# A change to a kernel

A Trainium2 kernel in raw Bass. Each change is traced through the code before it is run; then its result is given, and at the end why.

## The inputs

From the reference program:

~~~python
kernel_name = 'mk_macaron_d1_jaxref_r8_2db1e5'
~~~

The reference program's inputs, by name, type and shape:

~~~text
L0_attn_x: float32 [2, 1024, 128]
L0_attn_w_in: float32 [128, 128]
L0_attn_b_in: float32 [128]
L0_attn_a: float32 [128]
L0_attn_b: float32 [128]
L0_attn_w_out: float32 [128, 128]
L0_attn_b_out: float32 [128]
L0_ffn_Wqkv: float32 [6, 128, 3072]
L0_ffn_q_scale: float32 [6, 64]
L0_ffn_k_scale: float32 [6, 64]
L0_ffn_Wo: float32 [6, 1024, 128]
L0_ffn_ln_g: float32 [6, 128]
L0_ffn_ln_b: float32 [6, 128]
L0_ffn_W1: float32 [6, 128, 682]
L0_ffn_b1: float32 [6, 682]
L0_ffn_W2: float32 [6, 341, 128]
L0_ffn_b2: float32 [6, 128]
~~~

## The kernel

This version passes the check below. Parts that the changes do not touch are left out, as marked.

~~~python
from contextlib import ExitStack
import numpy as np
import concourse.bass as bass
from concourse import mybir
F32 = mybir.dt.float32
BF16 = mybir.dt.bfloat16
I32 = mybir.dt.int32
ALU = mybir.AluOpType
ACT = mybir.ActivationFunctionType
AX = mybir.AxisListType.X
P = 128
DEPTH, HEADS, DH, WIN = 6, 16, 64, 32
BATCH, SEQ = 2, 1024
INNER = HEADS * DH
PAIRS = HEADS // 2
POS = SEQ // P
TILES = BATCH * POS
LAYERS = 2 * DEPTH
N = DEPTH * TILES
T = LAYERS * TILES
SLOTS = BATCH * (POS + 1)
FH = P * 4 * 2 // 3
FC = (FH + 2) // 3
QK_SCALE = 8.0
NEG = -1.0e30
RAW_G = DEPTH * 6
RAW_B, RAW_C = RAW_G + DEPTH, RAW_G + 2 * DEPTH
RAW = RAW_C + 3
NORM_EPS2 = 1e-24
RSQ_A, RSQ_B, RSQ_C = 1.87616674, -1.25120934, 0.37504339
WARM = 4
L_X, L_QKV, L_S, L_SM, L_AV, L_WO, L_F, L_F2 = 0, 1, 2, 3, 4, 4, 5, 6
M_X, M_ST, M_NORM, M_T, M_IN, M_OUT, M_Z = 7, 8, 9, 10, 11, 12, 13
FRONT = 6
UNROLL = 2
MID, MID_END = N - TILES + M_X - 1, N + M_Z
PREPARE = 3
X_NEXT = 4
GROUPS = ((0, 1), (1, X_NEXT), (X_NEXT, 10), (10, TILES))
OUT = T - TILES + L_F2 + 1
def macaron(nc, x_in, w_in, w_out, b_out, w_qkv, q_scale, k_scale, w_o,
            w_1, w_2, b_2, c_cols, c_rope, c_mask, c_ident, out):
    with ExitStack() as ctx:
        def sb(name, shape, dt=F32):
            return ctx.enter_context(nc.sbuf_tensor(name, [P] + shape, dt))
        def sem(name):
            return ctx.enter_context(nc.semaphore(name))
        Z = sb("Z", [SLOTS * P])
        rot = sb("rot", [2 * INNER])
        swp = sb("swp", [2 * INNER])
        xb = sb("xb", [TILES, P])
        sq = sb("sq", [2 * INNER])
        kT = sb("kT", [PAIRS, WIN + 2 * P])
        qT = sb("qT", [PAIRS, P])
        prob = sb("prob", [PAIRS, 2, 2 * WIN])
        pT = sb("pT", [PAIRS, P])
        oT = sb("oT", [PAIRS, P])
        va = sb("va", [2, INNER])
        vb = sb("vb", [INNER])
        wq = sb("wq", [2, 3 * INNER])
        wo = sb("wo", [2 * PAIRS * P])
        tab = sb("tab", [2 * 4 * POS * DH])
        rope = sb("rope", [4 * POS * DH])
        scl = sb("scl", [DEPTH + 1, 4, DH])
        w1 = sb("w1", [DEPTH * 2 * FH])
        w2 = sb("w2", [DEPTH * 3 * P])
        mask = sb("mask", [2 * 512], BF16)
        idf = sb("idf", [P])
        idb = sb("idb", [P], BF16)
        xsT = sb("xsT", [2, 1 + P])
        xs2 = sb("xs2", [P])
        xn = sb("xn", [P])
        xnT = sb("xnT", [P])
        fg = sb("fg", [3, P])
        hT = sb("hT", [3, P])
        rn = sb("rn", [2 * HEADS])
        rt = sb("rt", [2 * HEADS])
        rg = sb("rg", [2 * HEADS])
        ru = sb("ru", [2 * HEADS])
        mx = sb("mx", [HEADS])
# ... lines 81 to 93 left out
        mst = sb("mst", [2, 6])
        mmv = sb("mmv", [2, 2, 2])
        mrs = sb("mrs", [2, 2])
        mx_n = sb("mx_n", [P])
        mx_t = sb("mx_t", [P])
        mbh = sb("mbh", [P])
        ys = sb("ys", [2, P])
        winT = sb("winT", [P])
        woutT = sb("woutT", [P])
        boB = sb("boB", [P])
        proj = ctx.enter_context(nc.psum_tensor("proj", [P, 2, 512], F32))
        sps = ctx.enter_context(nc.psum_tensor("sps", [P, 2, 512], F32))
        tps = ctx.enter_context(nc.psum_tensor("tps", [P, PAIRS, P], F32))
        ops = ctx.enter_context(nc.psum_tensor("ops", [P, 2, 512], F32))
        d_id = sem("d_id")
        d_x = [sem(f"d_x{n}") for n in range(3)]
        d_tab = [sem(f"d_tab{n}") for n in range(2)]
        d_mask = sem("d_mask")
        d_cols, d_mlp, d_late = sem("d_cols"), sem("d_mlp"), sem("d_late")
        d_wq0, d_wq, d_wo = sem("d_wq0"), sem("d_wq"), sem("d_wo")
        d_xs2 = sem("d_xs2")
        d_vb = sem("d_vb")
        d_out = sem("d_out")
        c_zero, c_zero2 = sem("c_zero"), sem("c_zero2")
        s_idb, s_mask = sem("s_idb"), sem("s_mask")
        c_kf, c_scl = sem("c_kf"), sem("c_scl")
        c_sig = sem("c_sig")
        n_st, n_ag, n_eps, n_pow = sem("n_st"), sem("n_ag"), sem("n_eps"), sem("n_pow")
        m_x1, m_st, m_ag, m_ve, m_rs, m_xn = [sem(n) for n in ("m_x1", "m_st", "m_ag", "m_ve", "m_rs", "m_xn")]
        m_xT, m_bh, m_y, m_bo = [sem(n) for n in ("m_xT", "m_bh", "m_y", "m_bo")]
        m_x2, m_st2, m_ag2, m_ve2, m_rs2, m_z = [sem(n) for n in ("m_x2", "m_st2", "m_ag2", "m_ve2", "m_rs2", "m_z")]
        f_out = sem("f_out")
        p_xT, p_qT, p_kT, p_S, p_pT = sem("p_xT"), sem("p_qT"), sem("p_kT"), sem("p_S"), sem("p_pT")
        p_qkv = [sem(f"p_qkv{c}") for c in range(4)]
        p_v = [sem(f"p_v{c}") for c in range(2)]
        p_f = [sem(f"p_f{c}") for c in range(2)]
        p_O, p_wo, p_xnT, p_f2 = [sem(n) for n in ("p_O", "p_wo", "p_xnT", "p_f2")]
        a_xT, a_qT, a_kT, a_pT, a_oT = [sem(n) for n in ("a_xT", "a_qT", "a_kT", "a_pT", "a_oT")]
        a_sq = [sem(f"a_sq{c}") for c in range(4)]
        a_v = [sem(f"a_v{c}") for c in range(2)]
        a_car = sem("a_car")
        a_exp, a_xn, a_xnT, a_gelu = [sem(n) for n in ("a_exp", "a_xn", "a_xnT", "a_gelu")]
        v_bn, v_mv, v_ve, v_nb = [sem(n) for n in ("v_bn", "v_mv", "v_ve", "v_nb")]
        v_ab = [sem(f"v_ab{c}") for c in range(4)]
        v_red = [sem(f"v_red{g}") for g in range(2)]
        v_rs = sem("v_rs")
        v_mx, v_sub, v_sum, v_rec = [sem(n) for n in ("v_mx", "v_sub", "v_sum", "v_rec")]
        v_z1, v_h, v_z = [sem(n) for n in ("v_z1", "v_h", "v_z")]
        g_add, g_nm = [[sem(f"{n}{g}") for g in range(2)] for n in ("g_add", "g_nm")]
        g_tab0, g_tab, g_rstd, g_nrm = sem("g_tab0"), sem("g_tab"), sem("g_rstd"), sem("g_nrm")
        RS_STEPS = 12
        block = ctx.enter_context(nc.Block())
        class Step:
            def __init__(self, eng, reg, s, memo, ffn=None):
                self.eng, self.reg, self.s, self.memo, self.ffn = eng, reg, s, memo, ffn
            def on(self, lag):
                return self.reg is not None or 0 <= self.s - lag < T
            def mid(self, lag):
                if self.reg is not None or not 0 <= self.s - lag - (N - TILES) < TILES:
                    return None
                return self.s - lag - (N - TILES)
            def wait_mid(self, sm, lag):
                if self.reg is None:
                    t = min(self.s - lag - (N - TILES), TILES - 1)
                    if t >= 0:
                        self.eng.wait_ge(sm, t + 1)
            def val(self, key, f):
                if key not in self.memo:
                    self.memo[key] = self.eng.snap(f())
                return self.memo[key]
            def tile(self, lag):
                if self.reg is None:
                    return self.s - lag
                return self.reg + (self.s - lag)
            def parity(self, lag):
                return (self.s - lag) % 2
            def wait(self, sm, lag, per=1, base=0):
                if self.reg is None:
                    u = min(self.s - lag, T - 1)
                    if u < 0:
                        return
                    self.eng.wait_ge(sm, (u + 1) * per + base)
                elif per == 1:
                    self.eng.wait_ge(sm, self.count(lag, base))
                else:
                    c = (self.s - lag + 1) * per + base
                    self.eng.wait_ge(sm, self.val(("w", per, c), lambda: self.reg * per + c))
            def count(self, lag, base=0):
                c = self.s - lag + 1 + base
                return self.val(("w", c), lambda: self.reg + c)
            def wait_pair(self, sms, lag, per):
                if self.reg is None:
                    u = min(self.s - lag, T - 1)
                    if u >= 0:
                        self.eng.wait_ge(sms[u % 2], (u // 2 + 1) * per)
                else:
                    c = (self.s - lag) // 2 * per + per
                    self.eng.wait_ge(sms[(self.s - lag) % 2],
                                     self.val(("w", per // 2, c), lambda: self.reg * (per // 2) + c))
            def wait_even(self, sm, lag):
                if self.reg is None:
                    u = self.s - lag
                    if u >= 0:
                        self.eng.wait_ge(sm, u // 2 + 1)
                else:
                    c = (self.s - lag) // 2 + 1
                    self.eng.wait_ge(sm, self.val(("even", c), lambda: self.reg // 2 + c))
            def wait_within(self, sm, lag, per, n):
                c = (self.s - lag) * per + n
                if self.reg is None:
                    self.eng.wait_ge(sm, c)
                else:
                    self.eng.wait_ge(sm, self.val(("w", per, c), lambda: self.reg * per + c))
            def off(self, name, lag, f):
                if self.reg is None:
                    return f(self.tile(lag))
                return self.val((name, self.s - lag), lambda: f(self.tile(lag)))
            def slot(self, lag, back=0, part=0):
                return self.off(("slot", back, part), lag,
                                lambda u: (u % TILES + (u // POS) % 2 + 1 - back) * P + part)
            def layer(self, lag, width):
                return self.off(("layer", width), lag, lambda u: ((u // TILES) % DEPTH) * width)
            def layer_parity(self, lag, width):
                return self.off(("lp", width), lag, lambda u: ((u // TILES) % 2) * width)
        def unrolled(eng, step, first, end, between=None):
            for s in range(first, end):
                step(Step(eng, None, s, {}))
                if between is not None:
                    between(s)
        def looped(eng, step, first, end, layer=None):
            odd = first % 2
            assert (end - first) % UNROLL == 0
            with eng.Fori(first - odd, end - odd, UNROLL) as i:
                memo = {}
                for j in range(UNROLL):
                    step(Step(eng, i, odd + j, memo, layer))
        def pipeline(eng, step, between=None, mid_end=MID_END, end=T, last=T + L_F2):
            unrolled(eng, step, 0, FRONT, between)
            unrolled(eng, step, FRONT, last)
        def pipeline_by_layer(eng, step, between=None):
# ... lines 234 to 244 left out
            unrolled(eng, step, at, T + L_F2)
        def heads(ap):
            return ap.rearrange("p (h d) -> p h d", d=DH)
        def halves(ap):
            return ap.rearrange("p (h a d) -> p h a d", a=2, d=DH // 2)
        def tiles3(ap):
            return ap.rearrange("p (t d) -> p t d", d=P)
        CHUNKS = PAIRS
        WQ = 3 * INNER // CHUNKS
        Q_CHUNKS = -(-2 * INNER // WQ)
        FIRST_Q, FIRST_O = CHUNKS - Q_CHUNKS + 1, 1
        W_Q, W_O = L_S, L_WO
# ... lines 257 to 275 left out
        def _(sp):
            def load_q(layer, at_q, at):
                sp.dma_start(wq[:, :, :].rearrange("p a n -> p (a n)")[:, at_q],
                             w_qkv[layer].rearrange("a p n -> p (a n)")[:, at]).then_inc(d_wq, 16)
            def load_o(layer, at_o, rows):
                sp.dma_start(wo[:, at_o], w_o[layer].rearrange("a p n -> (a p) n")[rows]).then_inc(d_wo, 16)
            def load_weights(k):
                if k.reg is None:
# ... lines 284 to 316 left out
            def shift(k, lag, dst, sm):
                hf, cut = P // 2, P - 16
                new, tail, left = k.slot(lag), k.slot(lag, 0, hf), k.slot(lag, 1, hf)
                sp.dma_start(dst[:, 0:hf], Z[:, bass.ds(new, hf)]).then_inc(sm, 16)
                sp.dma_start(dst[1:cut + 1, hf:P], Z[0:cut, bass.ds(tail, hf)]).then_inc(sm, 16)
                sp.dma_start(dst[cut + 1:P, hf:P], Z[cut:P - 1, bass.ds(tail, hf)]).then_inc(sm, 16)
                sp.dma_start(dst[0:1, hf:P], Z[P - 1:P, bass.ds(left, hf)]).then_inc(sm, 16)
            def load_x(n, ts):
                sp.dma_start(xb[:, ts, :], x_tiles[:, ts, :]).then_inc(d_x[n], 16)
            load_x(0, slice(0, 1))
            load_x(1, slice(1, X_NEXT))
            def between(s):
                if s == 0:
                    load_q(slice(0, 1), slice(INNER, 2 * INNER), slice(INNER, 2 * INNER))
                    for c in range(FIRST_Q - 1):
                        w = INNER // (FIRST_Q - 1)
                        at = slice(2 * INNER + c * w, 2 * INNER + (c + 1) * w)
                        if c == 0:
                            sp.wait_ge(d_wq, 16)
                        load_q(slice(0, 1), at, at)
                elif s == 1:
                    sp.dma_start(cols[:, :], c_cols).then_inc(d_cols, 16)
                    sp.dma_start(wo[:, 0:PAIRS * P].rearrange("p (c n) -> p c n", n=P),
                                 w_o[0].rearrange("(c p) n -> p c n", p=P)).then_inc(d_wo, 16)
                    for dst, src in mlp_consts:
                        sp.dma_start(dst, src).then_inc(d_mlp, 16)
                elif s == 2:
                    for dst, src in late_consts:
                        sp.dma_start(dst, src).then_inc(d_late, 16)
            def step(k):
                if k.reg is not None:
                    for lag in (L_X, L_WO):
                        k.slot(lag), k.slot(lag, 0, P // 2), k.slot(lag, 1, P // 2)
                if k.on(L_SM):
                    k.wait(a_v[0], L_SM)
                    k.wait(p_O, L_AV)
                    par = k.parity(L_SM)
                    sp.dma_start(vb[WIN:P, :], va[0:P - WIN, par, :]).then_inc(d_vb, 16)
                    sp.dma_start(vb[0:WIN, :], va[P - WIN:P, 1 - par, :]).then_inc(d_vb, 16)
                load_weights(k)
                if k.on(L_WO):
                    k.wait(v_z1, L_WO)
                    shift(k, L_WO, xs2[:, :], d_xs2)
                if k.reg is None and k.s >= OUT:
                    t = k.s - OUT
                    sp.wait_ge(f_out, t + 1)
                    sp.dma_start(out[t // POS, (t % POS) * P:(t % POS + 1) * P, :], xb[:, t, :]).then_inc(d_out, 16)
            sp.wait_ge(c_zero2, 1)
            pipeline(sp, step, between, mid_end=N + TILES, end=OUT - 1, last=OUT + TILES)
            sp.wait_ge(d_out, 16 * TILES)
            sp.wait_ge(d_wq, 16 * (CHUNKS * LAYERS + FIRST_Q - W_Q // 2))
            sp.wait_ge(d_wo, 16 * (CHUNKS * LAYERS + FIRST_O - W_O // 2))
        @block.tensor
        def _(pe):
            mm, tr = nc.tensor.matmul, nc.tensor.transpose
            def weights(k, lag, sm, chunks):
                n = chunks - CHUNKS + (FIRST_Q if sm is d_wq else FIRST_O)
                if k.reg is None:
                    pe.wait_ge(sm, ((k.tile(lag) // TILES) * CHUNKS + n) * 16)
                else:
                    pe.wait_ge(sm, k.off(("weights", n), lag, lambda u: ((u // TILES) * CHUNKS + n) * 16))
            wq2 = wq[:, :, :].rearrange("p a n -> p (a n)")
            def project(k, c):
                w = k.layer_parity(L_QKV, 3 * INNER)
                mm(proj[:, c % 2, :], xsT[:, k.parity(L_QKV), 0:P],
                   wq2[:, bass.ds(w + c * 512, 512)], start=True, stop=True).then_inc(p_qkv[c], 1)
            def values(k, c):
                w = k.layer_parity(L_S, 3 * INNER)
                mm(proj[:, c, :], xsT[:, k.parity(L_S), 0:P], wq2[:, bass.ds(w + (4 + c) * 512, 512)],
                   start=True, stop=True).then_inc(p_v[c], 1)
            def transpose_rot(g, done):
                for p in range(PAIRS):
                    last = tr(tps[:, p, :], rot[:, g * INNER + p * P:g * INNER + (p + 1) * P], idf[:, :])
                last.then_inc(done, 1)
            def hidden(k, a):
                at = (k.ffn if k.reg is not None else (k.s - L_F) // TILES % DEPTH) * 2 * FH
                for c in range(3):
                    rows = min(FC, FH - c * FC)
                    last = mm(proj[0:rows, a, c * P:(c + 1) * P],
                              w1[:, at + a * FH + c * FC:at + a * FH + c * FC + rows],
                              xnT[:, :], start=True, stop=True, skip_group_check=True)
                last.then_inc(p_f[a], 1)
            def idle(n):
                for _ in range(n):
                    mm(ops[:, 1, 0:3 * P], hT[:, 0, :], hT[:, :, :].rearrange("p c n -> p (c n)"), start=True, stop=True,
                       skip_group_check=True)
            def scores(k):
                first = k.off("first", L_S, lambda u: ((POS - 1 - u % POS) // (POS - 1)) * 512)
                par = k.parity(L_S)
                for ty in range(2):
                    m = mask[:, bass.ds(first, 512)] if ty == 0 else mask[:, 0:512]
                    mm(sps[:, ty, :], idb[:, :], m, start=True, stop=False, skip_group_check=True)
                for p in range(PAIRS):
                    for ty in range(2):
                        for g in range(2):
                            for hp in range(2):
                                w = 2 * ty + g
                                at, rows = par * P + w * WIN, slice(hp * DH, (hp + 1) * DH)
                                to = (2 * g + (hp ^ ty)) * WIN
                                last = mm(sps[to:to + WIN, ty, p * 64:(p + 1) * 64], qT[rows, p, w * WIN:(w + 1) * WIN],
                                          kT[rows, p, at:at + 2 * WIN], start=False, stop=True, skip_group_check=True)
                last.then_inc(p_S, 1)
            def attend(k):
                par = k.parity(L_AV)
                for p in range(PAIRS):
                    for g in range(2):
                        for hp in range(2):
                            for t in range(2):
                                o4 = ops[:, t, p * 64:(p + 1) * 64].rearrange("p (g i) -> p g i", g=2)
                                at = (2 * p + hp) * DH
                                rows = slice(t * DH, (t + 1) * DH)
                                v = vb[rows, at:at + DH] if g == 0 else va[rows, par, at:at + DH]
                                to = (2 * g + (hp ^ t)) * WIN
                                last = mm(o4[hp * DH:(hp + 1) * DH, g, :], v, pT[rows, p, to:to + WIN],
                                          start=True, stop=True, skip_group_check=True)
                last.then_inc(p_O, 1)
            def step(k):
                if k.on(L_QKV):
                    if k.reg is None and k.s == L_QKV:
                        pe.wait_ge(d_wq0, 16)
                    else:
                        weights(k, L_QKV, d_wq, Q_CHUNKS)
                    k.wait(a_xT, L_QKV)
                    for c in (1, 0):
                        k.wait((v_h, a_gelu)[c], L_F + 1)
                        if k.reg is None:
                            k.wait(a_v[c], L_S + 1)
                            k.wait(v_ab[2 + c], L_QKV + 1)
                        project(k, c)
                if k.s == 3:
                    idle(4)
                if k.on(L_AV):
                    k.wait(a_pT, L_AV)
                    k.wait(d_vb, L_AV, per=32)
                    k.wait(v_z1, L_WO + 1)
                    k.wait(v_z, L_F2 + 1, base=TILES)
                    k.wait_mid(m_bh, M_IN + 1)
                    k.wait_mid(m_x2, M_OUT + 1)
                if k.s in (1, 2):
                    idle(2)
                if k.on(L_S):
                    k.wait(g_nm[0], L_S)
                    k.wait(a_xT, L_X + 1)
                    k.wait(a_xnT, L_F + 1)
                    k.wait_mid(m_xT, M_T + 1)
                    transpose_rot(0, p_qT)
                if k.on(L_AV):
                    attend(k)
                if k.on(L_QKV):
                    if k.reg is None and k.s == L_QKV:
                        weights(k, L_QKV, d_wq, Q_CHUNKS)
                    for c in (2, 3):
                        k.wait(v_ab[c - 2], L_QKV)
                        project(k, c)
                if k.on(L_S):
                    k.wait(g_nm[1], L_S)
                    k.wait(a_qT, L_S)
                    transpose_rot(1, p_kT)
                if k.on(L_WO):
                    weights(k, L_WO, d_wo, CHUNKS)
                    k.wait(a_oT, L_WO)
                    w = k.layer_parity(L_WO, PAIRS * P)
                    for p in range(PAIRS):
                        last = mm(ops[:, 0, 0:P], oT[:, p, :], wo[:, bass.ds(w + p * P, P)], start=(p == 0),
                                  stop=(p == PAIRS - 1))
                    last.then_inc(p_wo, 1)
                if k.on(L_SM):
                    k.wait(g_nrm, L_SM)
                    k.wait(a_kT, L_S)
                    k.wait(a_xnT, L_F + 1)
                    for p in range(PAIRS):
                        last = tr(tps[:, p, :], prob[:, p, :, :].rearrange("p a b -> p (a b)"), idf[:, :])
                    last.then_inc(p_pT, 1)
                if k.on(L_F):
                    k.wait(a_xn, L_F)
                    k.wait(v_sub, L_S + 1)
                    tr(sps[:, 1, 0:P], xn[:, :], idf[:, :]).then_inc(p_xnT, 1)
                if k.on(L_F2):
                    if k.reg is None and k.s == L_F2:
                        pe.wait_ge(d_late, 16 * len(late_consts))
                    k.wait(v_h, L_F2)
                    k.wait(a_oT, L_AV)
                    if k.mid(M_IN) is not None:
                        k.wait_mid(m_xT, M_IN)
                        mm(ops[:, 1, 0:P], winT[:, :], mx_t[:, :], start=True, stop=True, skip_group_check=True)
                    if k.mid(M_OUT) is not None:
                        k.wait_mid(m_y, M_OUT)
                        mm(ops[:, 1, P:2 * P], ys[:, k.mid(M_OUT) % 2, :], woutT[:, :], start=True, stop=True,
                           skip_group_check=True)
                    at = k.layer(L_F2, 3 * P)
                    for c in range(3):
                        last = mm(ops[:, 1, 3 * P:4 * P], hT[0:FC, c, :], w2[0:FC, bass.ds(at + c * P, P)],
                                  start=(c == 0), stop=(c == 2))
                    last.then_inc(p_f2, 1)
                if k.on(L_S):
                    weights(k, L_S, d_wq, CHUNKS)
# ... lines 513 to 517 left out
                if k.on(L_X):
                    k.wait(a_kT, L_S)
                    k.wait(a_pT, L_SM)
                    if k.mid(M_T) is not None:
                        k.wait_mid(m_xn, M_T)
                        tr(tps[:, 5, :], mx_n[:, :], idf[:, :])
                    k.wait(v_z, L_X)
                    k.wait_mid(m_z, TILES)
                    tr(tps[:, 4, :], Z[:, bass.ds(k.slot(L_X), P)], idf[:, :]).then_inc(p_xT, 1)
                if k.on(L_F):
                    k.wait(a_xnT, L_F)
                    if k.s == L_F:
                        pe.wait_ge(d_mlp, 16 * len(mlp_consts))
                    for a in (1, 0):
                        k.wait(a_v[a], L_S)
                        hidden(k, a)
                if k.on(L_S):
# ... lines 535 to 538 left out
                    if k.parity(L_S) == 0:
                        k.wait_even(a_car, L_S)
                    if k.reg is None and k.s == L_S:
                        pe.wait_ge(s_idb, 1)
                        pe.wait_ge(s_mask, 1)
                    scores(k)
            pe.wait_ge(c_zero2, 1)
            idle(WARM)
            pe.wait_ge(d_id, 16)
            pe.wait_ge(c_zero, 1)
            pipeline(pe, step)
        @block.scalar
        def _(act):
            fn, cp = nc.scalar.activation, nc.scalar.copy
            def square(k, c):
                k.wait(p_qkv[c], L_QKV)
                fn(sq[:, c * 512:(c + 1) * 512], proj[:, c % 2, :], ACT.Square).then_inc(a_sq[c], 1)
            def values(k, c):
                k.wait(p_v[c], L_S)
                cp(va[:, k.parity(L_S), c * 512:(c + 1) * 512], proj[:, c, :]).then_inc(a_v[c], 1)
            def step(k):
                if k.on(L_QKV):
                    k.wait(v_red[0], L_QKV + 1)
                    square(k, 1)
                    square(k, 0)
                if k.on(L_SM):
                    k.wait(v_sub, L_SM)
                    fn(prob[:, :, :, :], prob[:, :, :, :], ACT.Exp).then_inc(a_exp, 1)
                if k.on(L_S):
                    k.wait(p_qT, L_S)
                    k.wait(p_S, L_S + 1)
                    cp(qT[:, :, :], tps[:, :, :]).then_inc(a_qT, 1)
                if k.on(L_AV):
                    k.wait(p_O, L_AV)
                    k.wait(p_wo, L_WO + 1)
                    cp(oT[:, :, :].rearrange("p a (t x) -> p t a x", t=2),
                       ops[:, :, :].rearrange("p t (a x) -> p t a x", x=2 * WIN)).then_inc(a_oT, 1)
                if k.on(L_QKV):
                    k.wait(v_red[1], L_QKV + 1)
                    square(k, 3)
                    square(k, 2)
                if k.on(L_S):
                    if k.parity(L_S) == 0:
                        k.wait(a_kT, L_S + 1)
                        k.wait(p_S, L_S + 1)
                        fl = k.off("flag", L_S, lambda u: u % TILES)
                        fn(kT[:, :, 0:WIN], kT[:, :, 2 * P:2 * P + WIN], ACT.Copy,
                           scale=kflag[:, bass.ds(fl, 1)]).then_inc(a_car, 1)
                    k.wait(p_kT, L_S)
                    k.wait(p_S, L_S + 1)
                    at = WIN + k.parity(L_S) * P
                    cp(kT[:, :, at:at + P], tps[:, :, :]).then_inc(a_kT, 1)
                if k.on(L_F):
                    k.wait(v_nb, L_F)
                    k.wait(p_xnT, L_F + 1)
                    fn(xn[:, :], xs2[:, :], ACT.Identity, bias=nb[:, 0:1], scale=rt2[:, 1:2]).then_inc(a_xn, 1)
                if k.on(L_SM):
                    k.wait(p_pT, L_SM)
                    k.wait(p_O, L_AV)
                    cp(pT[:, :, :], tps[:, :, :]).then_inc(a_pT, 1)
                if k.on(L_F):
                    k.wait(p_xnT, L_F)
                    k.wait(p_f[0], L_F + 1)
                    n = k.layer(L_F, 1)
                    fn(xnT[:, :], sps[:, 1, 0:P], ACT.Identity, bias=cols[:, RAW_B + n:RAW_B + n + 1],
                       scale=cols[:, RAW_G + n:RAW_G + n + 1]).then_inc(a_xnT, 1)
                if k.on(L_S):
                    k.wait(p_O, L_S + 2)
                    k.wait(d_vb, L_S + 1, per=32)
                    values(k, 1)
                    values(k, 0)
                if k.on(L_F):
                    k.wait(p_f[1], L_F)
                    k.wait(v_h, L_F + 1)
                    at = k.layer(L_F, 2)
                    for c in range(3):
                        rows = min(FC, FH - c * FC)
                        last = fn(fg[0:rows, c, :], proj[0:rows, 1, c * P:(c + 1) * P], ACT.Gelu,
                                  bias=cols[0:rows, bass.ds(at + c * 2 * DEPTH + 1, 1)])
                    last.then_inc(a_gelu, 1)
                if k.on(L_X):
                    k.wait(p_xT, L_X)
                    k.wait(p_v[0], L_X + 2)
                    hf, par = P // 2, k.parity(L_X)
                    cp(xsT[0:hf, par, 0:P], tps[0:hf, 4, :])
                    cp(xsT[hf:P, par, 1:P + 1], tps[hf:P, 4, :])
                    k.wait(a_xT, L_X + 1)
                    fn(xsT[hf:P, par, 0:1], xsT[hf:P, 1 - par, P:P + 1], ACT.Copy,
                       scale=0.0 if k.tile(L_X) % POS == 0 else 1.0).then_inc(a_xT, 1)
                if k.mid(M_T) is not None:
                    k.wait(p_xT, L_X)
                    cp(mx_t[:, :], tps[:, 5, :]).then_inc(m_xT, 1)
            def between(s):
                if s == 0:
                    act.dma_start(prob[:, :, :, :].rearrange("p a b c -> p (a b c)"), c_mask).then_inc(d_mask, 16)
                    act.dma_start(xb[:, X_NEXT:, :], x_tiles[:, X_NEXT:, :]).then_inc(d_x[2], 16)
                    for dst, src in tabs[1]:
                        act.dma_start(dst, src).then_inc(d_tab[1], 16)
                elif s == 1:
                    act.wait_ge(d_mask, 16)
                    cp(mask[:, :], prob[:, :, :, :].rearrange("p a b c -> p (a b c)")).then_inc(s_mask, 1)
                if s == FRONT - 1:
                    act.wait_ge(d_cols, 16)
                    fn(siga[:, :], cols[:, RAW_C + 1:RAW_C + 2], ACT.Sigmoid).then_inc(c_sig, 1)
            act.dma_start(idf[:, :], c_ident).then_inc(d_id, 16)
            act.dma_start(wq[:, 0, 0:INNER], w_qkv[0, :, 0:INNER]).then_inc(d_wq0, 16)
            for dst, src in reversed(tabs[0]):
                act.dma_start(dst, src).then_inc(d_tab[0], 16)
            act.wait_ge(d_id, 16)
            cp(idb[:, :], idf[:, :]).then_inc(s_idb, 1)
            act.wait_ge(c_zero, 1)
            act.wait_ge(c_zero2, 1)
            pipeline(act, step, between)
        @block.vector
        def _(dve):
            v = nc.vector
            def norm_stats(g):
                rows = range(*GROUPS[g])
                for t in rows:
                    last = v.bn_stats(sto[:, t, :], xb[:, t, :])
                last.then_inc(n_st, 1)
                dve.wait_ge(n_st, g + 1)
                for t in rows:
                    last = v.bn_aggr(mvo[:, t, :], sto[:, t, :])
                last.then_inc(n_ag, 1)
                dve.wait_ge(n_ag, g + 1)
                v.tensor_scalar(rstd[:, rows[0]:rows[-1] + 1], mvo[:, rows[0]:rows[-1] + 1, 1], 1e-5, None,
                                ALU.add).then_inc(n_eps, 1)
            def norm_apply(g):
                dve.wait_ge(n_pow, g + 1)
                for t in range(*GROUPS[g]):
                    v.tensor_scalar(zslot(t), xb[:, t, :], mvo[:, t, 0:1], rstd[:, t:t + 1],
                                    ALU.subtract, ALU.mult).then_inc(v_z, 1)
            xsq, rsq, usq = [sps[:, 0, 2 * HEADS * n:2 * HEADS * (n + 1)] for n in range(3)]
            def rsqrt(k, n):
                def after(m):
                    k.wait_within(v_rs, L_QKV, RS_STEPS, m)
# ... lines 676 to 730 left out
            def zslot(t):
                return Z[:, (t + t // POS + 1) * P:(t + t // POS + 2) * P]
            def middle(k):
                t = k.mid(M_OUT)
                if t is not None:
                    k.wait(p_f2, L_F2)
                    k.wait_mid(m_bo, M_OUT)
                    v.tensor_tensor(xb[:, t, :], xb[:, t, :], ops[:, 1, P:2 * P], ALU.add).then_inc(m_x2, 1)
                t = k.mid(M_IN)
                if t is not None:
# ... lines 741 to 775 left out
            def step(k):
# ... lines 777 to 794 left out
                if k.on(L_SM):
                    k.wait(a_exp, L_SM)
                    v.tensor_reduce(rs[:, :], prob[:, :, :, :].rearrange("p a t j -> p (a t) j"), AX,
                                    ALU.add).then_inc(v_sum, 1)
# ... lines 799 to 802 left out
                if k.on(L_SM):
                    k.wait(v_sum, L_SM)
                    k.wait(g_nrm, L_SM + 1)
                    v.reciprocal(rr[:, :], rs[:, :]).then_inc(v_rec, 1)
                if k.on(L_QKV):
# ... lines 808 to 820 left out
                if k.on(L_WO):
# ... lines 822 to 824 left out
                    zs = Z[:, bass.ds(k.slot(L_WO), P)]
                    v.tensor_tensor(zs, zs, ops[:, 0, 0:P], ALU.add).then_inc(v_z1, 1)
                if k.on(L_QKV):
                    rsqrt(k, 5)
                    rsqrt(k, 7)
                if k.on(L_F2):
# ... lines 831 to 834 left out
                    zs = Z[:, bass.ds(k.slot(L_F2), P)]
                    v.tensor_tensor(zs, zs, ops[:, 1, 3 * P:4 * P], ALU.add).then_inc(v_z, 1)
                if k.on(L_QKV):
                    for n in (8, 10, 11, 12):
                        rsqrt(k, n)
                middle(k)
                if k.on(L_F):
# ... lines 842 to 845 left out
                    for c in range(3):
                        rows = min(FC, FH - c * FC)
                        last = v.scalar_tensor_tensor(out=hT[0:rows, c, :], in0=proj[0:rows, 0, c * P:(c + 1) * P],
                                                      scalar=cols[0:rows, bass.ds(at + c * 2 * DEPTH, 1)], in1=fg[0:rows, c, :],
                                                      op0=ALU.add, op1=ALU.mult)
                    last.then_inc(v_h, 1)
                if k.on(L_S):
                    k.wait(p_S, L_S)
# ... lines 854 to 857 left out
                    v.tensor_tensor(prob[:, :, :, :].rearrange("p a t j -> p t a j"), s4,
                                    mx[:, :].rearrange("p (t a) -> p t a", t=2).unsqueeze(3)
                                    .to_broadcast([P, 2, PAIRS, 2 * WIN]), ALU.subtract).then_inc(v_sub, 1)
                if k.on(L_WO):
                    k.wait(d_xs2, L_WO, per=64)
                    v.bn_stats(st[:, :], xs2[:, :]).then_inc(v_bn, 1)
                if k.reg is None and k.on(L_F2) and k.tile(L_F2) >= T - TILES:
                    t = k.tile(L_F2) - (T - TILES)
# ... lines 866 to 869 left out
            v.memset(xsT[:, 1, P:P + 1], 0.0)
            v.memset(va[:, 1, :], 0.0).then_inc(c_zero, 1)
            dve.wait_ge(c_zero2, 1)
            for g in range(2):
# ... lines 874 to 876 left out
            def between(s):
                if s == 1:
                    dve.wait_ge(d_x[2], 16)
                    norm_stats(2)
                elif s == 2:
                    norm_apply(2)
                    norm_stats(3)
                elif s == PREPARE:
                    norm_apply(3)
                    dve.wait_ge(d_cols, 16)
                elif s == FRONT - 1:
                    dve.wait_ge(g_tab0, POS)
                    dve.wait_ge(c_sig, 1)
# ... lines 890 to 892 left out
        def _(pool):
            g_ = nc.gpsimd
            def tables(src, dst, scale):
                g_.tensor_tensor(tab[:, bass.ds(dst, 2 * DH)].rearrange("p (a d) -> p a d", d=DH),
                                 rope[:, bass.ds(src, 2 * DH)].rearrange("p (a d) -> p a d", d=DH),
                                 scl2[:, bass.ds(scale, DH)].unsqueeze(1).to_broadcast([P, 2, DH]),
                                 ALU.mult).then_inc(g_tab, 1)
            def first_tables(t):
                g_.tensor_tensor(tab4[:, :, t, :], rope4[:, :, t, :], scl[:, 0, :, :], ALU.mult).then_inc(g_tab0, 1)
            tab4 = tab[:, 0:4 * POS * DH].rearrange("p (k t d) -> p k t d", k=4, t=POS)
            scl2 = scl[:, :, :, :].rearrange("p l k d -> p (l k d)")
            def step(k):
                if k.on(L_F):
                    k.wait(v_ve, L_F)
                    k.wait(a_xn, L_F + 1)
                    g_.tensor_tensor(rt2[:, 1:2], rt2[:, 0:1], half[:, 0:1], ALU.pow).then_inc(g_rstd, 1)
                if k.on(L_SM):
                    k.wait(v_rec, L_SM)
                    pr = prob[:, :, :, :].rearrange("p a t j -> p (a t) j")
                    g_.tensor_tensor(pr, pr, rr[:, :].unsqueeze(2).to_broadcast([P, HEADS, 2 * WIN]),
                                     ALU.mult).then_inc(g_nrm, 1)
                if k.on(L_QKV):
                    for g in range(2):
                        k.wait(v_ab[1 + g], L_QKV)
                        r = rot[:, g * INNER:(g + 1) * INNER]
                        g_.tensor_tensor(r, r, swp[:, g * INNER:(g + 1) * INNER], ALU.add).then_inc(g_add[g], 1)
                    src = k.off("rsrc", L_QKV, lambda u: (u % TILES) * (2 * DH))
                    dst = k.off("rdst", L_QKV, lambda u: ((u + TILES) % (2 * TILES)) * (2 * DH))
                    sc = k.off("rscl", L_QKV, lambda u: ((u // 4) % (4 * DEPTH)) * DH + 4 * DH)
                    tables(src, dst, sc)
                    k.wait(v_rs, L_QKV, per=RS_STEPS)
                    for g in range(2):
                        k.wait(g_add[g], L_QKV)
                        r = heads(rot[:, g * INNER:(g + 1) * INNER])
                        g_.tensor_tensor(r, r, rn[:, g * HEADS:(g + 1) * HEADS].unsqueeze(2)
                                         .to_broadcast([P, HEADS, DH]), ALU.mult).then_inc(g_nm[g], 1)
                middle(k)
            def zslot(t):
                return Z[:, (t + t // POS + 1) * P:(t + t // POS + 2) * P]
            def middle(k):
                t = k.mid(M_Z)
                if t is not None:
                    k.wait_mid(m_rs2, M_Z)
                    g_.tensor_scalar(zslot(t), xb[:, t, :], mmv[:, 1, t % 2, 0:1], mrs[:, 1, t % 2:t % 2 + 1],
                                     ALU.subtract, ALU.mult).then_inc(m_z, 1)
                t = k.mid(M_NORM)
                if t is not None:
                    k.wait(p_xT, L_X)
                    k.wait_mid(m_rs, M_NORM)
                    g_.tensor_scalar(mx_n[:, :], xb[:, t, :], mmv[:, 0, t % 2, 0:1], mrs[:, 0, t % 2:t % 2 + 1],
                                     ALU.subtract, ALU.mult).then_inc(m_xn, 1)
                t = k.mid(M_T)
                if t is not None:
                    k.wait_mid(m_xn, M_T)
                    g_.tensor_tensor(xb[:, t, :], xb[:, t, :], boB[:, :], ALU.add).then_inc(m_bo, 1)
                for lag, n, ve, done in ((M_OUT, 1, m_ve2, m_rs2), (M_ST, 0, m_ve, m_rs)):
                    t = k.mid(lag)
                    if t is not None:
                        k.wait_mid(ve, lag)
                        r = mrs[:, n, t % 2:t % 2 + 1]
                        g_.tensor_tensor(r, r, half[:, 0:1], ALU.pow).then_inc(done, 1)
            def outer_pow(g):
                first, end = GROUPS[g]
                pool.wait_ge(n_eps, g + 1)
                part = rstd[:, first:end]
                g_.tensor_tensor(part, part, half[:, 0:end - first], ALU.pow).then_inc(n_pow, 1)
            g_.memset(half[:, :], -0.5)
            g_.memset(kflag[:, :], 1.0).then_inc(c_kf, 1)
            pool.wait_ge(c_kf, 1)
            g_.memset(kflag[:, 0:1], 0.0)
            g_.memset(kflag[:, POS:POS + 1], 0.0)
            for ap in (Z[:, 0:P], Z[:, (POS + 1) * P:(POS + 2) * P], rt2[:, :]):
                g_.memset(ap, 0.0)
            g_.memset(hT[:, :, :], 1.0).then_inc(c_zero2, 1)
            pool.wait_ge(c_zero2, 1)
            outer_pow(0)
            pool.wait_ge(d_tab[0], 16 * len(tabs[0]))
            for kind in (0, 2):
                for a in range(2):
                    last = g_.tensor_copy(scl[:, 0:DEPTH, kind + 1, a * DH // 2:(a + 1) * DH // 2],
                                          scl[:, 0:DEPTH, kind, (1 - a) * DH // 2:(2 - a) * DH // 2])
            last.then_inc(c_scl, 1)
            pool.wait_ge(c_scl, 1)
            first_tables(0)
            outer_pow(1)
            first_tables(1)
            g_.tensor_copy(scl[:, DEPTH, :, :], scl[:, 0, :, :]).then_inc(c_scl, 1)
            pool.wait_ge(c_scl, 2)
            def between(s):
                if s in (1, 2):
                    outer_pow(1 + s)
                if s == 1:
                    pool.wait_ge(d_tab[1], 16 * len(tabs[1]))
                    for t in range(2, POS):
                        first_tables(t)
            pipeline(pool, step, between)
_INS = ["L0_attn_x", "L0_attn_w_in", "L0_attn_w_out", "L0_attn_b_out",
        "L0_ffn_Wqkv", "L0_ffn_q_scale", "L0_ffn_k_scale", "L0_ffn_Wo", "L0_ffn_W1", "L0_ffn_W2", "L0_ffn_b2"]
_TRANSPOSED = ("L0_attn_w_in", "L0_attn_w_out")
def _columns(inputs):
    cols = np.zeros((P, RAW), np.float32)
    b1 = np.asarray(inputs["L0_ffn_b1"]).reshape(2 * DEPTH, FH)
    for c in range(3):
        part = b1[:, c * FC:(c + 1) * FC]
        cols[0:part.shape[1], c * 2 * DEPTH:(c + 1) * 2 * DEPTH] = part.T
    cols[:, RAW_G:RAW_G + DEPTH] = np.asarray(inputs["L0_ffn_ln_g"]).T
    cols[:, RAW_B:RAW_B + DEPTH] = np.asarray(inputs["L0_ffn_ln_b"]).T
    for n, name in enumerate(("L0_attn_b_in", "L0_attn_a", "L0_attn_b")):
        cols[:, RAW_C + n] = np.asarray(inputs[name])
    return {"cols": cols}
def _constants():
    f = np.float32
    half = np.arange(0, DH, 2, dtype=f)
    inv_freq = (f(1.0) / np.power(f(10000.0), half / f(DH), dtype=f)).astype(f)
    t = np.arange(SEQ, dtype=f)
    freqs = t[:, None] * inv_freq[None, :]
    freqs = np.concatenate([freqs, freqs], -1)
    base = ((half + f(0.4 * DH)) / f(1.4 * DH)).astype(f)
    scale = np.power(base[None, :], ((t - SEQ // 2) / f(WIN // 2))[:, None], dtype=f)
    scale = np.concatenate([scale, scale], -1)
    sign = np.where(np.arange(DH) < DH // 2, f(-1), f(1))
    cos, sin = np.cos(freqs), np.sin(freqs) * sign
    kinds = np.stack([cos * scale * f(QK_SCALE), sin * scale * f(QK_SCALE), cos / scale, sin / scale])
    rope = kinds.reshape(4, POS, P, DH).transpose(2, 0, 1, 3).reshape(P, 4 * POS * DH).astype(f)
    row = np.arange(P)
    i, g = (row % WIN)[:, None], (row // (2 * WIN))[:, None]
    j = (np.arange(512) % (2 * WIN))[None, :]
    usual = ((j < WIN) & (j >= i)) | ((j >= WIN) & (j - WIN <= i))
    first = np.where(g == 0, usual & (j >= WIN), usual)
    mask = np.concatenate([np.where(m, 0.0, NEG) for m in (usual, first)], 1).astype(f)
    return {"rope": rope, "mask": mask, "ident": np.eye(P, dtype=f)}
def kernel(**inputs):
    import concourse.bacc as _bacc
    from concourse.bass_utils import run_bass_kernel_spmd as _run
    nc = _bacc.Bacc("TRN2", target_bir_lowering=False, num_devices=1)
    arrays, args = {}, []
    for name in _INS:
        a = np.asarray(inputs[name])
        a = np.ascontiguousarray(a.T if name in _TRANSPOSED else a)
        arrays[f"in_{name}"] = a
        args.append(nc.dram_tensor(f"in_{name}", a.shape, mybir.dt.from_np(a.dtype), kind="ExternalInput").ap())
    for name, a in {**_columns(inputs), **_constants()}.items():
        arrays[f"const_{name}"] = a
        args.append(nc.dram_tensor(f"const_{name}", a.shape, mybir.dt.from_np(a.dtype), kind="ExternalInput").ap())
    out = nc.dram_tensor("out_0", (BATCH, SEQ, P), F32, kind="ExternalOutput").ap()
    macaron(nc, *args, out)
    r = _run(nc, [arrays], core_ids=[0])
    return r.results[0]["out_0"]
~~~

## The check

Each version is built for the chip and then run in the instruction-level simulator with its race detector on. The run must end, and the outputs must be finite and agree with the reference within bounds. A version can fail by a data race, a semaphore race, a deadlock, NaN or inf, wrong values, a read of memory that it has not written, or a refusal by the build. The simulator fills memory that was never written with NaN and refuses most reads of bytes that still belong to an earlier tile.

## Change 1, to the kernel above

~~~diff
--- before.py
+++ after.py
@@ -53,7 +53,7 @@
         kT = sb("kT", [PAIRS, WIN + 2 * P])
         qT = sb("qT", [PAIRS, P])
         prob = sb("prob", [PAIRS, 2, 2 * WIN])
-        pT = sb("pT", [PAIRS, P])
+        pT = sb("pT", [PAIRS * 2, 2, 2, WIN])
         oT = sb("oT", [PAIRS, P])
         va = sb("va", [2, INNER])
         vb = sb("vb", [INNER])
@@ -115,6 +115,7 @@
         d_vb = sem("d_vb")
         d_out = sem("d_out")
         c_zero, c_zero2 = sem("c_zero"), sem("c_zero2")
+        c_pz = sem("c_pz")
         s_idb, s_mask = sem("s_idb"), sem("s_mask")
         c_kf, c_scl = sem("c_kf"), sem("c_scl")
         c_sig = sem("c_sig")
@@ -405,7 +406,12 @@
                 par = k.parity(L_S)
                 for ty in range(2):
                     m = mask[:, bass.ds(first, 512)] if ty == 0 else mask[:, 0:512]
-                    mm(sps[:, ty, :], idb[:, :], m, start=True, stop=False, skip_group_check=True)
+                    for g in range(2):
+                        for hp in range(2):
+                            rows, of = slice(hp * DH, (hp + 1) * DH), hp * DH + g * WIN
+                            to = (2 * g + (hp ^ ty)) * WIN
+                            mm(sps[to:to + WIN, ty, :], idb[rows, of:of + WIN], m[rows, :], start=True, stop=False,
+                               skip_group_check=True)
                 for p in range(PAIRS):
                     for ty in range(2):
                         for g in range(2):
@@ -419,16 +425,14 @@
             def attend(k):
                 par = k.parity(L_AV)
                 for p in range(PAIRS):
+                    o4 = ops[:, p // 4, (p % 4) * P:(p % 4 + 1) * P].rearrange("p (t g i) -> p t g i", t=2, g=2)
                     for g in range(2):
                         for hp in range(2):
-                            for t in range(2):
-                                o4 = ops[:, t, p * 64:(p + 1) * 64].rearrange("p (g i) -> p g i", g=2)
-                                at = (2 * p + hp) * DH
-                                rows = slice(t * DH, (t + 1) * DH)
-                                v = vb[rows, at:at + DH] if g == 0 else va[rows, par, at:at + DH]
-                                to = (2 * g + (hp ^ t)) * WIN
-                                last = mm(o4[hp * DH:(hp + 1) * DH, g, :], v, pT[rows, p, to:to + WIN],
-                                          start=True, stop=True, skip_group_check=True)
+                            at = (2 * p + hp) * DH
+                            v = vb[:, at:at + DH] if g == 0 else va[:, par, at:at + DH]
+                            last = mm(o4[hp * DH:(hp + 1) * DH, :, g, :], v,
+                                      pT[:, 2 * p + g, hp, :, :].rearrange("p t i -> p (t i)"),
+                                      start=True, stop=True, skip_group_check=True)
                 last.then_inc(p_O, 1)
             def step(k):
                 if k.on(L_QKV):
@@ -571,8 +575,7 @@
                 if k.on(L_AV):
                     k.wait(p_O, L_AV)
                     k.wait(p_wo, L_WO + 1)
-                    cp(oT[:, :, :].rearrange("p a (t x) -> p t a x", t=2),
-                       ops[:, :, :].rearrange("p t (a x) -> p t a x", x=2 * WIN)).then_inc(a_oT, 1)
+                    cp(oT[:, :, :], ops[:, :, :].rearrange("p b (a x) -> p (b a) x", x=P)).then_inc(a_oT, 1)
                 if k.on(L_QKV):
                     k.wait(v_red[1], L_QKV + 1)
                     square(k, 3)
@@ -595,7 +598,15 @@
                 if k.on(L_SM):
                     k.wait(p_pT, L_SM)
                     k.wait(p_O, L_AV)
-                    cp(pT[:, :, :], tps[:, :, :]).then_inc(a_pT, 1)
+                    if k.s == L_SM:
+                        act.wait_ge(c_pz, 1)
+                    for t in range(2):
+                        rows = slice(t * DH, (t + 1) * DH)
+                        src = tps[rows, :, :]
+                        swapped = bass.AP(src.tensor, src.offset + t * WIN,
+                                          [list(src.ap[0]), [2 * WIN, 2 * PAIRS], [(1 - 2 * t) * WIN, 2], [1, WIN]])
+                        last = cp(pT[rows, :, :, t, :], swapped)
+                    last.then_inc(a_pT, 1)
                 if k.on(L_F):
                     k.wait(p_xnT, L_F)
                     k.wait(p_f[0], L_F + 1)
@@ -979,6 +990,8 @@
             g_.tensor_copy(scl[:, DEPTH, :, :], scl[:, 0, :, :]).then_inc(c_scl, 1)
             pool.wait_ge(c_scl, 2)
             def between(s):
+                if s == 0:
+                    g_.memset(pT[:, :, :, :, :], 0.0).then_inc(c_pz, 1)
                 if s in (1, 2):
                     outer_pow(1 + s)
                 if s == 1:
@@ -1015,7 +1028,7 @@
     kinds = np.stack([cos * scale * f(QK_SCALE), sin * scale * f(QK_SCALE), cos / scale, sin / scale])
     rope = kinds.reshape(4, POS, P, DH).transpose(2, 0, 1, 3).reshape(P, 4 * POS * DH).astype(f)
     row = np.arange(P)
-    i, g = (row % WIN)[:, None], (row // (2 * WIN))[:, None]
+    i, g = (row % WIN)[:, None], (row // WIN % 2)[:, None]
     j = (np.arange(512) % (2 * WIN))[None, :]
     usual = ((j < WIN) & (j >= i)) | ((j >= WIN) & (j - WIN <= i))
     first = np.where(g == 0, usual & (j >= WIN), usual)
~~~

### Trace

1. Hunks in order.
- `pT` grows from `[PAIRS, P]` (1024 floats per partition) to `[PAIRS * 2, 2, 2, WIN]` (2048 floats).
- A new semaphore `c_pz` is added.
- `scores`: the K=128 mask matmul becomes four K=64, M=32 matmuls per `ty`, into banks of `sps`.
- `attend`: 64 matmuls of K=64 become 32 of K=128, with a new layout in `ops`.
- The `oT` copy out of `ops` is rearranged.
- The `pT` copy becomes two ACT copies through a hand-built AP on `tps`, with a wait on `c_pz` at `k.s == L_SM`.
- Pool gains a memset of `pT` in `between(0)`.
- The mask constant takes `g` from `row // WIN % 2`.

2. Space. Visible large buffers, in floats: Z 2304, rot/swp/xb/sq 8192, kT 2304, qT/prob/pT/oT 4096, va/vb 3072, wq 6144, wo 2048, tab 4096, rope 2048, scl 1792, w1 4092, w2 2304, mask 512, idf and idb 192, and about 2500 for the rest. That is roughly 45,700 floats, or 183 KB; the new `pT` adds 4 KiB. The Trainium skill puts the usable size near 208 KiB per partition. The unseen lines 81 to 93 cannot be summed, but the margin is well over 5 KiB.

3. Mask matmul values. `of = hp*64 + g*32`, `rows = hp*64..hp*64+63`. `idb[rows, of:of+32]` has its ones at local rows g*32+i, so the output row i is mask row hp*64+g*32+i. For hp=1, g=0, ty=0: mask rows 64..95 go to partitions `to = (0 + 1)*32` = 32..63. With the old constant, row 64 had g=1; with the new one, 64//32%2 = 0, so g=0. Destination quadrant 32..63 holds g=0 in the score loop (`2 * g + (hp ^ ty)`). For hp=0, g=1: rows 32..63 now have g=1 and go to partitions 64..95. All four quadrants are covered for both values of ty: hp^ty runs over 0 and 1. The constant and the block permutation agree.

4. Does clearing bits harm a neighbour? A `start=True` matmul clears bits only in the bank and the quadrants written, and M=32 at `to` writes one quadrant. The four quadrants are disjoint, each gets one start over 512 columns, and score matmuls follow on the same queue with `start=False`, adding. Row tiles: mask and score matmuls on quadrant `2g+(hp^ty)` of bank ty both use row half hp, so no two different row tiles of this function meet in one bank and quadrant. The operands start at partitions 0 or 64, the outputs at multiples of 32; the score matmuls use exactly these positions. The waits in front of the call are untouched; 535-538 are left out but unchanged.

5. The `swapped` AP. `tps` partition is ty*64+j after the transpose of `prob`, and its column in pair p is `(2g + (hp^ty))*32 + i`. For t=0: offset 0, steps 64 over 16, 32 over 2, 1 over 32, so index (2p+g, hp, i) reads p*128+g*64+hp*32+i. For t=1: offset +32, step -32: hp=0 reads g*64+32, hp=1 reads g*64. That is hp^1, as wanted. Bounds for t=1: the highest is 32+960+31 = 1023, the lowest is 0; both inside the 1024 elements. `src.ap[0]` keeps the partition step and count 64. Source and destination both are `[64, 16, 2, 32]`, float32, PSUM to SBUF on ScalarE, which is legal.

6. Are the zeros there? ACT writes only (rows 0..63, t=0) and (rows 64..127, t=1). The other two halves come only from the memset. Pool's `unrolled` calls step(0), where no stage of Pool is on, then `between(0)`: memset, `c_pz` = 1. ACT's first L_SM tile is at s=3, `self.s - lag` = 0, and `k.s == L_SM` holds there; `act.wait_ge(c_pz, 1)` stands before both copies. PE's first read is at s=4 behind `k.wait(a_pT, L_AV)` (value 1), so memset, then `c_pz`, then copy, then `a_pT`, then matmul form a chain. Nothing shown writes those halves later.

7. Could that wait hang? Before the memset, Pool waits on `n_eps` 1 and 2, `d_tab[0]`, and its own `c_kf`, `c_zero2` and `c_scl`. ACT issues `tabs[0]` before its pipeline; the DVE statistics come from `d_x[0]` and `d_x[1]`. None needs ACT's step 3, so no cycle appears.

8. Attend values. o4 for p sits at bank p//4, columns (p%4)*128 with t, g, i. For p=5, g=1, hp=0: bank 1, columns 128+t*64+32+i. The moving operand `pT[:, 11, 0, :, :]` is `[128, 64]` contiguous; output is `[64, 2, 32]`, 64 elements per partition. Row t of the contraction carries only its own 64 partitions of V, the other half multiplies zeros. `vb` is fully written by the two DMAs (rows 32..127 and 0..31), with `va[:, 1, :]` zeroed at the start, so zero times V is finite. The old code read the same union of V rows. Free dims 2x32 against 64 differ in rank, not in count; nothing shown settles whether the builder compares rank, so that stays a small risk.

9. The `oT` copy. Old: `oT[a, t*64+x]` from bank t. New: `oT[4b+a', x]` from bank b, with x = t*64+g*32+i. For p=5: b=1, a'=1, index 5. The contents match what the `wo` matmul reads. Shapes are `[128, 8, 128]` on both sides.

10. Hazards on `ops`. Both banks were written completely before and are now; the waits ahead (`v_z1`, `v_z`, `m_bh`, `m_x2`) stay in place and precede all 32 matmuls. Each `start=True` output accumulates nothing, so cleared bits in the bank lose no sum. The K=128 tiles now match `idle`, `wo` and the K=114 `w2` matmuls, removing a row-tile difference. ACT reads `ops` after `p_O`, as before.

11. Hazards on `pT` and `tps`. At step s, ACT waits `p_O` for tile s-4 before writing tile s-3, so the previous attend has read `pT`. Only the second copy increments `a_pT`; the Trainium skill describes ScalarE as strict FIFO, so the last of the pair stands for both. PE writes `tps` 4 and 5 after `k.wait(a_pT, L_SM)`, and `transpose_rot(0, ...)` comes after the `a_pT` wait of the preceding step or of L_AV. `p_pT` precedes both copies.

12. Other operands. The memset is a contiguous float32 SBUF write on GpSimd, four free dims that collapse to one; an ISA pattern has four pairs. `m[rows, :]` slices a view whose `first` is a Python int, because `pipeline` on PE is fully unrolled.

13. Weighing. No fault was found. The riskiest new access is the full-height read of `pT` in `attend`, which needs the zero halves; `act.wait_ge(c_pz, 1)` followed by `a_pT` closes it. Builder handling of the rank-3 matmul output and the negative-step AP is the remaining doubt. The forecast is a pass.

Verdict before the run: it passes the check (chance of passing: 84 in 100).

### Result

The version passed the check.

## Why change 1 passed

A near version failed with a data race:

~~~text
RaceCondition: Serialization hazard (Pool instruction with Q7 core 0 writing SBUF partitions 64-79 then Pool instruction with Q7 core 4 writing SBUF partitions 64-79): the earlier instruction is Pool instruction #24 and engine Pool is only synchronized with Pool instructions through #22 when the current instruction issues; two Q7 cores both reading, or both writing, the same 16 SBUF partitions at the same time can corrupt data and hang the Pool engine (seen on trn2 hardware). Make the Pool engine wait for the earlier instruction's completion before it issues the current one.
Earlier instruction:
[cut]
~~~

From that version to this one:

~~~diff
--- before.py
+++ after.py
@@ -451,6 +451,4 @@
                     idle(4)
                 if k.on(L_AV):
-                    if k.reg is None and k.s == L_AV:
-                        pe.wait_ge(c_pz, 1)
                     k.wait(a_pT, L_AV)
                     k.wait(d_vb, L_AV, per=32)
@@ -601,4 +599,6 @@
                     k.wait(p_pT, L_SM)
                     k.wait(p_O, L_AV)
+                    if k.s == L_SM:
+                        act.wait_ge(c_pz, 1)
                     for t in range(2):
                         rows = slice(t * DH, (t + 1) * DH)
@@ -992,6 +992,5 @@
             def between(s):
                 if s == 0:
-                    g_.memset(pT[0:DH, :, :, 1, :], 0.0)
-                    g_.memset(pT[DH:P, :, :, 0, :], 0.0).then_inc(c_pz, 1)
+                    g_.memset(pT[:, :, :, :, :], 0.0).then_inc(c_pz, 1)
                 if s in (1, 2):
                     outer_pow(1 + s)
~~~

The change's easiest place to break is the new Pool write. In the near version `g_.memset(pT[DH:P, :, :, 0, :], 0.0)` starts at partition 64. The message counts Q7 cores from the operand's start, so core 0 writes partitions 64-79. A later full-height Pool instruction gives those partitions to core 4. Pool was synchronized only through #22 while the earlier instruction was #24: the last Pool wait on its own work before the memsets is `pool.wait_ge(c_scl, 2)`, and `c_pz` was not waited for by Pool. The second instruction is cut from the message; likely it is the first full-height `g_.tensor_tensor(r, r, swp[...], ALU.add)` in Pool's next step.

The passing line `g_.memset(pT[:, :, :, :, :], 0.0)` starts at 0 and covers 128 partitions, so it gives each core the same partitions as its full-height neighbours. The rule comes from the message; the Trainium skill adds that consecutive Pool instructions are no barrier between cores.

The full memset also covers the halves that ACT writes, so it must be complete before both copies, or late zeros could erase probabilities; `act.wait_ge(c_pz, 1)` orders this. In the near version the halves were disjoint and a wait on PE sufficed. The full memset without the ACT wait was not run.

On a chip. No chip run of this version is shown, and a pass in the simulator leaves that open.

The trace in hindsight. The forecast was right. Step 6's chain memset, `c_pz`, ACT copies, `a_pT`, PE read holds. The trace did not test the memset against its Pool neighbours: step 12 settled only operand legality, so the core-to-partition risk shown by the near run stayed unexamined, although the full-height operand closes it. Step 7's source for the DVE statistics rests partly on left-out lines. The pass settles the open doubts of steps 8 and 13 for the build and simulator: the rank-3 matmul output and the negative-step AP are accepted and give right values there.

To carry over. If widening the operand makes it overlap another engine's write, the two must be ordered: check whether the waits already there do this, and add one if they do not.
